# A change to a kernel

A Trainium2 kernel in raw Bass. Each change is traced through the code before it is run; then its result is given, and at the end why.

## The inputs

From the reference program:

~~~python
kernel_name = 'mk_flamingo_gated_d1_seqx_r4_f0c29f'
~~~

The reference program's inputs, by name, type and shape:

~~~text
x: float32 [64, 128, 512]
ctx_2048: float32 [64, 128, 512]
g_xattn: float32 [1]
g_ffn: float32 [1]
L0_xattn_Wh: float32 [4, 128, 128]
L0_xattn_wg_w: float32 [512, 512]
L0_xattn_wo_w: float32 [512, 512]
L0_xattn_gn_gamma: float32 [512]
L0_xattn_gn_beta: float32 [512]
L0_ffn_gate_w: float32 [1408, 512]
L0_ffn_up_w: float32 [1408, 512]
L0_ffn_down_w: float32 [512, 1408]
L0_ffn_gate_s: float32 [1408]
L0_ffn_up_s: float32 [1408]
L0_ffn_down_s: float32 [512]
~~~

## The kernel

This version passes the check below. Parts that the changes do not touch are left out, as marked.

~~~python
import numpy as np
import concourse.bass as bass
from concourse import mybir
from contextlib import ExitStack
B, S, D, H, HD, NI = 64, 128, 512, 4, 128, 11
INTER = NI * 128
NG = B // 4
LATE = B - 4
NS = 8
NP = (NG - NS) // 2
SEMAPHORES = (
# ... lines 12 to 18 stand in the diff
    + ["p1", "p2", "p3", "p4", "p5", "p6", "p7", "p1c", "p5c", "sa", "sb", "oph", "hsh"]
    + ["sand", "opt", "opl", "oplp", "hsl", "u2", "c12", "c21", "c22", "ha", "hb"]
# ... lines 21 to 27 stand in the diff
        self.engine, self.s, self.seen = engine, s, {}
    def wait_ge(self, name, value):
        if self.seen.get(name, 0) < value:
            self.seen[name] = value
            self.engine.wait_ge(self.s[name], value)
def ctl(g, h):
    return 4 * g + h - 1
# ... lines 35 to 41 stand in the diff
    return len(PARTS) * m + n + 1
# ... lines 43 to 48 left out
def gated_layer(nc, x, ctx_t, wh, wh_t, wg, wo, gate_t, up_t, down_t, cols, rows, decay, eye, out):
    f32, f32r, u32, i32 = mybir.dt.float32, mybir.dt.float32r, mybir.dt.uint32, mybir.dt.int32
# ... lines 51 to 53 left out
    stack = ExitStack()
    with stack:
        def sb(name, shape, dt=f32):
            return stack.enter_context(nc.sbuf_tensor(name, shape, dt))
        def f(ap):
            return ap.bitcast(f32)
        at = {}
        def placed(name, shape, dt=f32):
            at[name] = -(-nc.sbuf_base // 32) * 32
            return sb(name, shape, dt)
        def over(name, base, kib, shape, dt=f32):
            return nc.alloc_sbuf_tensor_at(name, shape, dt, offset=at[base] + int(1024 * kib))
# ... lines 66 to 68 left out
        wgs = [xreg[:, 2048 * i:2048 * i + 2048].rearrange("p (k n) -> p k n", k=4) for i in range(2)]
# ... lines 70 to 74 left out
        tbuf = misc[:, 0:1024].rearrange("p (t n) -> p t n", t=2)
        wyt = [placed(f"wyt{i}", [128, 4, 256], f32r) for i in range(2)]
        turned = [placed(f"turned{i}", [128, 4, 256]) for i in range(2)]
        down = xreg[:, 0:NI * 512].rearrange("p (i n) -> p i n", i=NI)
        a_sb = [placed(f"a{i}", [128, 512], f32r) for i in range(2)]
        xbuf = placed("xbuf", [128, 2, 512])
# ... lines 81 to 86 left out
        xnt = [[part(16 * b + 8 * i, 512, k=4) for i in range(2)] for b in range(2)]
# ... lines 88 to 101 left out
        xr = placed("xr", [128, 8, 512])
# ... lines 103 to 110 stand in the diff
        mv = sb("mv", [128, 8, 2])
        rs = sb("rs", [128, 8])
        st2 = sb("st2", [128, 4, 6])
        mv2 = sb("mv2", [128, 8, 2])
# ... lines 115 to 126 stand in the diff
        fb = over("fb", "reg", 60, [128, 2, 4, 256])
        hall = over("hall", "reg", 0, [128, NI, 1024])
        hsp = [[over(f"hsp{b}{part}", "wyt0", 11 * b + 5.5 * part, [128, NI, 128], f32r) for part in range(2)] for b in range(2)]
        wbuf = [over(f"wbuf{i}", *place, [128, 2, 7, 128], f32r) for i, place in enumerate((("reg", 52), ("raw", 0), ("xr", 0)))]
        p1b = [over(f"p1b{i}", "xn", 2 * i, [128, 512]) for i in range(2)]
# ... lines 132 to 138 stand in the diff
        ptb = stack.enter_context(nc.psum_tensor("ptb", [128, 4, 128], f32))
# ... lines 140 to 146 stand in the diff
        wy_s = nc.dram_tensor("wy_scratch", [2, 128, D], f32, kind="Internal").ap()
        x2_s = nc.dram_tensor("x2_scratch", [B // 2, 2, 128, D], f32, kind="Internal").ap()
# ... lines 149 to 170 left out
        def down_bank(t):
            if t < 4 * NS:
                return banks[2 * ((15 * (t // 4) + 11 + t % 4) % 2)]
            return py(t)
# ... lines 175 to 178 left out
        def bank_y(t):
            return of_ps(0, 1) if t in (1, 3) else ptb[:, :, :]
# ... lines 181 to 184 left out
        def pw(t):
            return pyb[:, :] if t < LATE else banks[2 + t % 2]
# ... lines 187 to 192 left out
        def wyt_of(t):
# ... lines 194 to 199 stand in the diff
            return x2t[i][:, :, 256 * (q % 2):256 * (q % 2) + 256]
        s = {name: stack.enter_context(nc.semaphore(f"s_{name}")) for name in SEMAPHORES}
        block = stack.enter_context(nc.Block())
        @block.sync
        def _(e):
# ... lines 205 to 219 left out
            def v_store(t):
                p.wait_ge("vev", t + 1)
# ... lines 222 to 228 stand in the diff
                at = 1408 * (c - 8) + 704 * half
                e.dma_start(stg[:, :], down_flat[:, at:at + 704]).then_inc(s["lowld"], 16)
            def v_load(q):
                if q >= 4:
                    p.wait_ge("vlop", q - 3)
                elif q:
                    p.wait_ge("vlo", q)
                else:
                    p.wait_ge("ctlo", ctl(NG - 1, 3))
# ... lines 238 to 252 stand in the diff
                else:
                    p.wait_ge("xn", 2 * q + 58)
# ... lines 255 to 260 left out
            def residual(q):
# ... lines 262 to 264 left out
                else:
                    p.wait_ge("wolo", 4)
                    p.wait_ge("alo", 1)
                e.dma_start(xr[:, 4 + 2 * (q % 2):6 + 2 * (q % 2), :], x1_s[:, 2 * q:2 * q + 2, :]).then_inc(s[f"res{q % 2}"], 16)
# ... lines 269 to 279 stand in the diff
            def sums_store(u):
                k, half = divmod(u, 2)
# ... lines 282 to 288 stand in the diff
                    e.dma_start(ws_s[:, :, k, o, :].rearrange("j p n -> p j n"),
                                src[row + 128 * k:row + 128 * k + 128, :].rearrange("p (j n) -> p j n", n=128)).then_inc(s["gst"], 16)
            def weights_in(n):
                if n < 3:
                    p.wait_ge("sst", 64)
                    p.wait_ge("gst", 96)
# ... lines 295 to 301 stand in the diff
                    p.wait_ge("x1s1", 16 * (B // 4))
# ... lines 303 to 305 left out
            def pair_in(q):
                p.wait_ge("x2s", 16 * (q - 1))
                if q < 2 * NS + 4:
                    p.wait_ge("wo", B)
                else:
                    p.wait_ge("opl", 5 * ((q - 2 * NS) // 4))
                to = fb if q % 4 < 2 else fa
                blocks_in(x2_s[q], to[:, q % 2, :, :], "x2l")
            def blocks_in(scratch, dst, name):
                src = scratch.rearrange("t (u r) (c a j) -> a r c (t u) j", u=4, c=4, a=4)
# ... lines 316 to 326 stand in the diff
# ... lines 327 to 335 left out
            e.dma_start(xr[:, 7, :].rearrange("p (h n) -> p h n", h=4), wh.rearrange("h d e -> d h e")).then_inc(s["whr2"], 16)
            ct_load(0, 0)
            x_load(2)
# ... lines 339 to 345 stand in the diff
# ... lines 346 to 349 left out
                if g < 12:
                    if g >= 8:
                        p.wait_ge(f"scr{g % 2}", 16 * (g // 2))
                    src, dst, _ = chunks[g]
# ... lines 354 to 401 left out
# ... lines 402 to 411 stand in the diff
# ... lines 412 to 416 left out
            for g in range(NS):
                for step in range(15):
# ... lines 419 to 426 left out
# ... lines 427 to 451 stand in the diff
                            for q in range(4):
                                pair_in(2 * NS + q)
# ... lines 454 to 457 left out
            out_store(2 * NS - 1)
            for m in range(NP):
# ... lines 460 to 468 stand in the diff
                        residual(q)
                        residual(q + 1)
                    if n and j and n + 2 < NI * NP:
# ... lines 472 to 477 stand in the diff
# ... lines 478 to 487 left out
        def _(e):
# ... lines 489 to 515 left out
            def v_hi(q):
# ... lines 517 to 523 left out
                e.copy(vs_of(q)[0], raw[:, 0:2, :]).then_inc(s["vhi"])
            def wo_hi(k):
# ... lines 526 to 545 stand in the diff
                e.copy(x2_pair(q, 0), turned[1][:, :, :]).then_inc(s["tb2h"])
# ... lines 547 to 651 left out
            p.wait_ge("cols", 16)
# ... lines 653 to 663 stand in the diff
            x2_hi(1)
            w_out(LATE + 3)
# ... lines 666 to 676 stand in the diff
                    if step < 11:
                        silu(g, step)
# ... lines 679 to 686 stand in the diff
            for m in range(NP):
# ... lines 688 to 704 left out
        def _(e):
# ... lines 706 to 723 left out
                e.tensor_tensor(xt_to(t, 1), bank_x(t), f(xt_to(t, 0)), ALU.subtract).then_inc(s["tbxe"])
# ... lines 725 to 732 left out
                e.tensor_tensor(wgs[1][:, k, :], tmp[:, k, :], f(wgs[0][:, k, :]), ALU.subtract).then_inc(s["wglo"])
# ... lines 734 to 741 left out
            def low_bits(src, name):
                p.wait_ge("ones", 3)
                for other, count in checks.items():
                    p.wait_ge(other, count)
                width = src.shape[-1]
                e.scalar_tensor_tensor(lowacc[:, 0:width], src.bitcast(u32), 0xFFF, lowacc[:, 0:width],
                                       ALU.bitwise_and, ALU.bitwise_or).then_inc(s[name])
                checks[name] += 1
            def low_weights(c, half):
# ... lines 751 to 753 left out
                else:
                    p.wait_ge("lowld", 16 * (2 * c + half - 15))
                    low_bits(stg[:, :], "and")
# ... lines 757 to 763 stand in the diff
            def wo_lo(k):
# ... lines 765 to 806 stand in the diff
                p.wait_ge("tg", 1)
                e.scalar_tensor_tensor(xr[:, t % 4, :], py(t), tg[:, 0:1], xr[:, t % 4, :], ALU.mult, ALU.add).then_inc(s["x1"])
            def stats2(t):
                p.wait_ge("x1", t + 1)
                e.bn_stats(st2[:, t % 4, :], xr[:, t % 4, :]).then_inc(s["st2"])
                p.wait_ge("st2", t + 1)
                e.bn_aggr(mv2[:, t % 8, :], st2[:, t % 4, :]).then_inc(s["mv2"])
            def norm2(t):
# ... lines 815 to 823 stand in the diff
            def x2_lo(t):
                p.wait_ge("tb2h", t + 1)
                e.tensor_tensor(x2_to(t, 1), bank_y(t), f(x2_to(t, 0)), ALU.subtract).then_inc(s["tb2e"])
            def x2_blocks(t):
                p.wait_ge("xn2", t + 1)
                if t >= 6:
                    p.wait_ge("x2s", 16 * (t // 2 - 2))
                e.transpose(xbuf[:, t % 2, :], xn[:, t % 2, :]).then_inc(s["x2b"])
# ... lines 832 to 920 left out
            def hidden(g, j):
# ... lines 922 to 924 left out
                e.scalar_tensor_tensor(tmp[:, m % 3, :], banks[2 * (n % 2) + 1], colsb[:, NI + j:NI + j + 1], tmp[:, m % 3, :],
                                       ALU.mult, ALU.mult).then_inc(s["h"])
            def finish(t):
# ... lines 928 to 934 stand in the diff
                e.tensor_tensor(xr[:, 4 + t % 4, :], xr[:, 4 + t % 4, :], yb, ALU.add).then_inc(s["of"])
# ... lines 936 to 1020 left out
            e.scalar_tensor_tensor(xr[:, 7, :], xr[:, 7, :], -1.0, xr[:, 7, :], ALU.mult, ALU.max).then_inc(s["ad"])
            p.wait_ge("ad", 2)
            e.tensor_scalar(a_sb[0][:, :], xr[:, 7, :], 1.0, None, ALU.max).then_inc(s["ahi"])
# ... lines 1024 to 1027 left out
            e.tensor_copy(flag[:, :], ptb[0:1, 0, 0:1]).then_inc(s["flag"])
            wo_lo(0)
            wo_lo(1)
# ... lines 1031 to 1052 stand in the diff
            norm2(0)
# ... lines 1054 to 1064 left out
            x2_lo(2)
# ... lines 1066 to 1076 stand in the diff
                        hidden(g, step - 1)
                    if step == 0 and g:
# ... lines 1079 to 1085 stand in the diff
                    if g == NS - 1 and step >= 11:
# ... lines 1087 to 1109 stand in the diff
                            stats2(t + 1)
            for m in range(NP):
# ... lines 1112 to 1122 left out
                    hidden_b(n)
# ... lines 1124 to 1132 stand in the diff
            p = Program(e, s)
            powers = [0]
            def power(dst, var, eps, name):
# ... lines 1136 to 1151 stand in the diff
                    p.wait_ge("v", 4 * g - 4)
# ... lines 1153 to 1156 left out
            def v_pair_lo(q):
                p.wait_ge("vhi", q + 1)
# ... lines 1159 to 1176 stand in the diff
            def p15(n):
# ... lines 1178 to 1192 left out
                e.tensor_tensor(hid[1][:, m % 11, :], tmp[:, m % 3, :], f(hid[0][:, m % 11, :]), ALU.subtract).then_inc(s["hlo"])
# ... lines 1194 to 1227 left out
            y_rstd(3)
            rstd2(0)
# ... lines 1230 to 1252 stand in the diff
            for m in range(NP):
# ... lines 1254 to 1262 left out
        def _(e):
            p = Program(e, s)
            def three(dst, lhs, rhs, k, n):
                for i, (a, b) in enumerate(((0, 0), (0, 1), (1, 0))):
                    last = e.matmul(dst, lhs[a], rhs[b], start=(k == 0 and i == 0), stop=(k == n - 1 and i == 2))
                return last
            def four(bank, src):
                for k in range(4):
                    last = e.transpose(bank[:, k, :], src[:, 128 * k:128 * k + 128], ident[:, :])
                return last
# ... lines 1273 to 1285 left out
            def v(t, half):
# ... lines 1287 to 1295 left out
                for h in (2 * half, 2 * half + 1):
                    for n, (i, q) in enumerate(((0, 0), (1, 0), (0, 1))):
                        last = e.matmul(ps[t % 2][:, h, :, :], ct[g % 2][i][:, h, 128 * b:128 * b + 128],
                                        wh_and_z(q, h, b), start=(n == 0), stop=(n == 2))
# ... lines 1300 to 1308 stand in the diff
                    p.wait_ge("vev", B)
# ... lines 1310 to 1337 stand in the diff
                    p.wait_ge("tbwe", t + 3)
# ... lines 1339 to 1394 left out
            def seven(exact, n):
# ... lines 1396 to 1417 left out
# ... lines 1418 to 1424 stand in the diff
# ... lines 1425 to 1453 left out
            def first_groups(exact):
                for g in range(NS):
                    for step in range(15):
# ... lines 1457 to 1463 stand in the diff
                            up_mm(exact, g, step)
# ... lines 1465 to 1468 left out
            wt = xr[:, 6, :].rearrange("p (h n) -> p h n", h=4)
            for h in range(4):
                last = e.matmul(pz[0][:, 128 * h:128 * h + 128], wt[:, h, :], wt[:, h, :], start=True, stop=True)
# ... lines 1472 to 1517 left out
# ... lines 1518 to 1532 stand in the diff
# ... lines 1533 to 1554 left out
def kernel(x, ctx_2048, g_xattn, g_ffn, L0_xattn_Wh, L0_xattn_wg_w, L0_xattn_wo_w, L0_xattn_gn_gamma, L0_xattn_gn_beta,
# ... lines 1556 to 1560 left out
    def laid(a):
        return _np.ascontiguousarray(a)
    c = {k: _np.asarray(v) for k, v in dict(
        x=x, ctx=ctx_2048, gx=g_xattn, gf=g_ffn, wh=L0_xattn_Wh, wg=L0_xattn_wg_w, wo=L0_xattn_wo_w,
        gamma=L0_xattn_gn_gamma, beta=L0_xattn_gn_beta, gw=L0_ffn_gate_w, uw=L0_ffn_up_w, dw=L0_ffn_down_w,
        gs=L0_ffn_gate_s, us=L0_ffn_up_s, ds=L0_ffn_down_s).items()}
    arrays = {
# ... lines 1568 to 1573 left out
        "in_gate_t": laid(c["gw"].T),
        "in_up_t": laid(c["uw"].T),
# ... lines 1576 to 1583 stand in the diff
    nc = _bacc.Bacc("TRN2", target_bir_lowering=False, num_devices=1, dynamic_dma_scratch_size=256)
    args = [nc.dram_tensor(n, a.shape, _mybir.dt.from_np(a.dtype), kind="ExternalInput").ap() for n, a in arrays.items()]
# ... lines 1586 to 1589 left out
~~~

## The check

Each version is built for the chip and then run in the instruction-level simulator with its race detector on. The run must end, and the outputs must be finite and agree with the reference within bounds. A version can fail by a data race, a semaphore race, a deadlock, NaN or inf, wrong values, a read of memory that it has not written, or a refusal by the build. The simulator fills memory that was never written with NaN and refuses most reads of bytes that still belong to an earlier tile.

## Change 1, to the kernel above

~~~diff
--- before.py
+++ after.py
@@ -12,7 +12,7 @@
     ["xf", "eye", "whr", "whr2", "wgr", "cols", "rows", "dec", "wor", "wor3", "dld", "outb", "lowld", "vld"]
     + [f"xl{i}" for i in range(4)]
     + [f"{name}{i}" for name in ("ct", "vst", "wst", "wl", "xa", "x1s", "res", "out") for i in range(2)]
-    + ["wys0", "wys1", "wyl", "x2s", "x2l"]
+    + ["wys", "wyl", "x2s", "x2l"]
     + ["scr0", "scr1", "wld0", "wld1"]
     + ["ones", "eps", "rs", "rs2", "cthi", "ctlo", "sadd", "p15"]
     + ["wq0", "wq1", "wq2", "sst", "gst"]
@@ -21,7 +21,7 @@
     + ["G", "tbx", "tbw", "tb2", "z", "v", "w", "lows", "o", "wo", "gm", "um", "dn"]
     + ["tbxh", "tbwh", "tb2h", "Ghi", "whhi", "cthf", "zhi", "wghi", "vev", "wev", "vhi", "wohi", "tg", "si", "hhi"]
     + ["st", "mv", "xn", "tbxe", "tbwe", "tb2e", "Glo", "whlo", "ctlf", "zlo", "wglo", "acc", "and", "low", "lowm"]
-    + ["ad", "ahi", "alo", "flag", "vlo", "vlop", "wolo", "y1", "y2", "wy", "wylo", "wyb", "x2b", "x1", "st2", "mv2", "xn2", "ds", "h", "hlo"]
+    + ["ad", "ahi", "alo", "flag", "vlo", "vlop", "wolo", "nm", "nr", "aff", "wm", "wylo", "wyb", "x2b", "x1", "st2", "mv2", "nm2", "xn2", "ds", "h", "hlo"]
     + ["oe", "of"])
 class Program:
     def __init__(self, engine, s):
@@ -35,7 +35,7 @@
 def first_step(q):
     return 7 * (q - 3) // 2 + 1 if q > 2 else -2
 def pieces(n):
-    return [(q, n - first_step(q)) for q in range(2, B // 2) if 0 <= n - first_step(q) <= 12]
+    return [(q, n - first_step(q)) for q in range(2, B // 2) if 0 <= n - first_step(q) <= 11]
 PARTS = [(0, 0, 5), (1, 0, 5), (0, 5, 9), (1, 5, 9), (0, 9, NI), (1, 9, NI)] + [(i, *part) for i in range(2, 8) for part in ((0, 5), (5, NI))]
 def parts_with(m, i, unit):
     n = [k for k, (tile, first, end) in enumerate(PARTS) if tile == i and first <= unit < end][0]
@@ -103,8 +103,9 @@
         xn = placed("xn", [128, 2, 512])
         tmp = sb("tmp", [128, 4, 512])
         raw = placed("raw", [128, 4, 512])
-        colsb = sb("colsb", [128, 2 * NI + 2])
-        rowsb = sb("rowsb", [128, 3, 512])
+        colsb = sb("colsb", [128, 2 * NI + 10])
+        ds = sb("ds", [128, 512])
+        nbuf = placed("nbuf", [128, 2, 512])
         ident = sb("ident", [128, 128])
         tg = sb("tg", [128, 2])
         st = sb("st", [128, 4, 6])
@@ -115,12 +116,13 @@
         rs2 = sb("rs2", [128, 8])
         lowm = sb("lowm", [128, 1])
         ones = sb("ones", [128, 1])
-        nhalf = sb("nhalf", [128, 1])
+        nhalf = sb("nhalf", [128, 2])
+        nm = sb("nm", [128, 8])
+        nm2 = sb("nm2", [128, 8])
         flag = sb("flag", [1, 1], i32)
-        gamma, beta, ds = rowsb[:, 0, :], rowsb[:, 1, :], rowsb[:, 2, :]
         yb = tmp[:, 3, :]
-        sums = over("sums", "wyt0", 0, [128, 6, 4, 128])
-        lowacc = over("lowacc", "wyt0", 12, [128, 768], u32)
+        sums = [over(f"sums{i}", "wyt0", 12 * i, [128, 6, 4, 128]) for i in range(2)]
+        lowacc = over("lowacc", "nbuf", 0, [128, 768], u32)
         units = [("gate", 4 * i) for i in range(11)] + [("reg", 68 + 4 * i) for i in range(3)]
         oper = [[over(f"op{i}{part}", *units[2 * i + part], [128, 2, 512], f32r) for part in range(2)] for i in range(7)]
         fa = over("fa", "reg", 44, [128, 2, 4, 256])
@@ -132,7 +134,7 @@
         p5b = [over(f"p5b{i}", "misc", 2 * i, [128, 512]) for i in range(2)]
         u2b = over("u2b", "reg", 80, [128, 512])
         c12b = over("c12b", "reg", 82, [128, 512])
-        c22b, c21b = gamma, beta
+        c22b, c21b = nbuf[:, 0, :], nbuf[:, 1, :]
         ps = [stack.enter_context(nc.psum_tensor(f"ps{i}", [128, 4, 2, 128], f32)) for i in range(2)]
         banks = [p[:, 2 * i:2 * i + 2, :, :].rearrange("p a b n -> p (a b n)") for p in ps for i in range(2)]
         po = stack.enter_context(nc.psum_tensor("po", [128, 2, 2, 256], f32))
@@ -140,7 +142,7 @@
         pyb = stack.enter_context(nc.psum_tensor("pyb", [128, 512], f32))
         pz = [po[:, i, :, :].rearrange("p a n -> p (a n)") for i in range(2)]
         v_s = nc.dram_tensor("v_scratch", [128, B, D], f32, kind="Internal").ap()
-        w_s = nc.dram_tensor("w_scratch", [128, B, D], f32, kind="Internal").ap()
+        w_s = nc.dram_tensor("w_scratch", [NG, 128, 4, 512], f32, kind="Internal").ap()
         gate_s = nc.dram_tensor("gate_scratch", [D, INTER], f32, kind="Internal").ap()
         up_s = nc.dram_tensor("up_scratch", [D, INTER], f32, kind="Internal").ap()
         down_s = nc.dram_tensor("down_scratch", [INTER, D], f32, kind="Internal").ap()
@@ -194,6 +196,10 @@
             if t in (1, 3):
                 return wyt_first
             return [w[:, :, 128 * (t % 2):128 * (t % 2) + 128] for w in wyt]
+        def wt_of(q):
+            return xbuf[:, :, :].rearrange("p t (k n) -> p (t k) n", n=256) if q == 1 else raw[:, 2:4, :].rearrange("p t (k n) -> p (t k) n", n=256)
+        def tile_of(pair, t):
+            return pair[:, :, 128 * (t % 2):128 * (t % 2) + 128]
         def wo_from(k):
             return xr[:, 4 + k, :] if k < 3 else stg[:, 0:512]
         def x2_pair(q, i):
@@ -222,7 +228,7 @@
                 e.dma_start(v_s[:, t, :], tmp[:, 2 + t % 2, :]).then_inc(s[f"vst{t % 2}"], 16)
             def w_store(t):
                 p.wait_ge("wev", t + 1)
-                e.dma_start(w_s[:, t, :], tmp[:, t % 2, :]).then_inc(s[f"wst{t % 2}"], 16)
+                e.dma_start(w_s[t // 4, :, t % 4, :], tmp[:, t % 2, :]).then_inc(s[f"wst{t % 2}"], 16)
             def low_load(c, half):
                 n = 2 * c + half
                 p.wait_ge("and", n)
@@ -238,15 +244,19 @@
                 p.wait_ge("vst0", 16 * (q + 1))
                 p.wait_ge("vst1", 16 * (q + 1))
                 e.dma_start(raw[:, 0:2, :], v_s[:, 2 * q:2 * q + 2, :]).then_inc(s["vld"], 16)
-            def w_load(t):
-                if t >= 6:
-                    p.wait_ge("wyb", t - 5)
-                elif t >= 2:
-                    p.wait_ge("tbw", t - 1)
-                else:
+            def w_load(q):
+                if q == 0:
                     p.wait_ge("ctlo", ctl(NG - 1, 3))
-                p.wait_ge(f"wst{t % 2}", 16 * (t // 2 + 1))
-                e.dma_start(raw[:, 2 + t % 2, :], w_s[:, t, :]).then_inc(s[f"wl{t % 2}"], 16)
+                elif q == 1:
+                    p.wait_ge("sst", 64)
+                    p.wait_ge("sand", 16)
+                elif q == 2:
+                    p.wait_ge("tbwe", 2)
+                else:
+                    p.wait_ge("wylo", q - 2)
+                p.wait_ge("wst0", 32 * (q // 2 + 1))
+                p.wait_ge("wst1", 32 * (q // 2 + 1))
+                e.dma_start(wt_of(q), w_s[q // 2, :, :, 256 * (q % 2):256 * (q % 2) + 256]).then_inc(s[f"wl{q % 2}"], 16)
             def x_again(q):
                 if q >= 2:
                     p.wait_ge(f"x1s{q % 2}", 16 * (q // 2))
@@ -269,11 +279,11 @@
             def out_store(q):
                 p.wait_ge("of", 2 * q + 2)
                 e.dma_start(out_v[:, 2 * q:2 * q + 2, :], xr[:, 4 + 2 * (q % 2):6 + 2 * (q % 2), :]).then_inc(s[f"out{q % 2}"], 16)
-            def wy_out(t):
-                p.wait_ge("wyb", t - 3)
-                if t >= 6:
-                    p.wait_ge("wyl", 64 * (t // 2 - 2))
-                e.dma_start(wy_s[t % 2], tbuf[:, t % 2, :]).then_inc(s[f"wys{t % 2}"], 16)
+            def y_out(q):
+                p.wait_ge("wyb", 2 * q - 2)
+                if q > 2:
+                    p.wait_ge("wyl", 64 * (q - 2))
+                e.dma_start(wy_s.rearrange("t p n -> p t n"), tbuf).then_inc(s["wys"], 16)
             def x2_out(q):
                 p.wait_ge("x2b", 2 * q - 2)
                 e.dma_start(x2_s[q].rearrange("t p n -> p t n"), xbuf[:, :, :]).then_inc(s["x2s"], 16)
@@ -282,7 +292,7 @@
                 j0, j1 = ((0, 6), (6, 11))[half]
                 p.wait_ge("sadd", 4 * u + 4)
                 e.dma_start(ws_s[j0:j1, :, k, S1:S4 + 1, :].rearrange("j p o n -> p j (o n)"),
-                            sums[:, 0:j1 - j0, :, :].rearrange("p j o n -> p j (o n)")).then_inc(s["sst"], 16)
+                            sums[u % 2][:, 0:j1 - j0, :, :].rearrange("p j o n -> p j (o n)")).then_inc(s["sst"], 16)
             def weights_copy(o):
                 src, row = {G1: (gate_s, 0), G2: (gate_s, 256), U2: (up_s, 256)}[o]
                 for k in range(2):
@@ -295,7 +305,7 @@
                 if n == 0:
                     p.wait_ge("o", B // 2)
                 if n == 1:
-                    p.wait_ge("wyb", B - 4)
+                    p.wait_ge("wylo", B // 2 - 2)
                     p.wait_ge("vlop", B // 2 - 3)
                 if n == 2:
                     p.wait_ge("x1s0", 16 * (B // 4))
@@ -316,11 +326,9 @@
                 for a in range(4):
                     to = dst[32 * a:32 * a + 32, :, :].rearrange("r c (x j) -> r c x j", j=32)
                     e.dma_start(to, src[a]).then_inc(s[name], 16)
-            def wy_in(q):
-                p.wait_ge("wys0", 16 * (q - 1))
-                p.wait_ge("wys1", 16 * (q - 1))
-                if q > 2:
-                    p.wait_ge("wylo", q - 2)
+            def y_in(q):
+                p.wait_ge("wys", 16 * (q - 1))
+                p.wait_ge(*(("wm", q + 2) if q > 2 else ("wm", 4)))
                 blocks_in(wy_s, turned[0], "wyl")
             def x2_in(q):
                 p.wait_ge("x2s", 16 * (q - 1))
@@ -339,7 +347,7 @@
             e.dma_start(tmp[:, :, :], wg.rearrange("(k p) n -> p k n", p=128)).then_inc(s["wgr"], 16)
             x_load(3)
             e.dma_start(colsb[:, :], cols).then_inc(s["cols"], 16)
-            e.dma_start(rowsb[:, :, :], rows).then_inc(s["rows"], 16)
+            e.dma_start(ds[:, :], rows).then_inc(s["rows"], 16)
             for g in range(NG):
                 more = g + 1 < NG
                 if g in (7, 9, 11, 13):
@@ -402,10 +410,6 @@
             w_store(LATE)
             w_store(LATE + 1)
             w_store(LATE + 2)
-            w_load(2)
-            w_load(3)
-            w_load(4)
-            w_load(5)
             w_store(LATE + 3)
             v_load(3)
             p.wait_ge("scr0", 96)
@@ -427,25 +431,21 @@
                     if g == 0 and 5 <= step < 8:
                         weights_copy((G1, G2, U2)[step - 5])
                     for q, piece in pieces(15 * g + step):
-                        if piece == 12:
+                        if piece == 11:
                             x2_out(q)
                             x1_store(q)
                         if piece == 3:
-                            wy_out(2 * q)
-                            if q + 1 < B // 2:
-                                w_load(2 * q + 2)
+                            y_out(q)
+                            y_in(q)
                         if piece == 2 and q + 2 < B // 2:
                             v_load(q + 2)
                         if piece == 4:
-                            wy_out(2 * q + 1)
-                            if q + 1 < B // 2:
-                                w_load(2 * q + 3)
-                            wy_in(q)
-                        if piece == 6:
+                            w_load(q)
+                        if piece == 5:
                             x_again(q)
-                    if g + 1 < NS and step == (9 if g else 11):
+                    if g + 1 < NS and step == (9 if g else 10):
                         x2_in(2 * g + 2)
-                    if g + 1 < NS and step == (12 if g else 14):
+                    if g + 1 < NS and step == (12 if g else 13):
                         x2_in(2 * g + 3)
                     if g == NS - 1:
                         if step == 5:
@@ -460,9 +460,6 @@
                 q = 2 * NS + 4 * m
                 for j in range(NI):
                     n = NI * m + j
-                    if j == 3 and m + 1 < NP:
-                        for i in range(4):
-                            pair_in(q + 4 + i)
                     if j == 2 and m:
                         out_store(q - 1)
                     if j == 6:
@@ -472,6 +469,8 @@
                         weights_in(n + 2)
                     if j == NI - 1 and m + 1 < NP:
                         weights_in(n + 3)
+                    if j in (2, 4, 6, 8) and m + 1 < NP:
+                        pair_in(q + 3 + j // 2)
                 out_store(q)
                 residual(q + 2)
                 out_store(q + 1)
@@ -526,20 +525,53 @@
                 p.wait_ge("wor" if k < 3 else "wor3", 16)
                 p.wait_ge("v", B - 4)
                 e.copy(wos[0][k], wo_from(k)).then_inc(s["wohi"])
+            def y_normal(t):
+                p.wait_ge("o", t // 2 + 1)
+                p.wait_ge("nm", t + 1 if t < 4 else t // 2 + 3)
+                p.wait_ge("mv", B + t // 2 * 2 + 2)
+                if t >= 6:
+                    p.wait_ge("wyb", t - 5)
+                elif t >= 2:
+                    p.wait_ge("tbw", t - 1)
+                e.activation(nbuf[:, t % 2, :].rearrange("p (a n) -> p a n", a=2), po[:, :, t % 2, :], ACT.Identity,
+                             bias=nm[:, t % 8:t % 8 + 1], scale=rs[:, t % 8:t % 8 + 1]).then_inc(s["nr"])
+            def affine(dst, src):
+                for k in range(4):
+                    last = e.activation(dst[:, k, :], src[:, k, :], ACT.Identity, bias=colsb[:, 2 * NI + 6 + k:2 * NI + 7 + k],
+                                        scale=colsb[:, 2 * NI + 2 + k:2 * NI + 3 + k])
+                last.then_inc(s["aff"])
+            def y_affine(t):
+                p.wait_ge("cols", 16)
+                p.wait_ge("tbw", t + 1)
+                if t >= 2:
+                    p.wait_ge("wm", t - 1)
+                affine(tile_of(turned[0], t), bank_y(t))
+            def y_pair_affine(q):
+                p.wait_ge("wyl", 64 * (q - 1))
+                affine(turned[0], turned[0])
             def wy_hi(t):
-                p.wait_ge("tbw", t + 1)
+                p.wait_ge("wm", t + 1)
                 if t == 1:
                     p.wait_ge("w", LATE)
                 elif t:
                     p.wait_ge("wo", {2: 1, 3: 2}.get(t, t))
-                e.copy(wyt_of(t)[0][:, :, :], bank_y(t)).then_inc(s["tbwh"])
+                e.copy(wyt_of(t)[0][:, :, :], tile_of(wt_of(t // 2), t)).then_inc(s["tbwh"])
+            def norm2_pair(q):
+                for t in (2 * q, 2 * q + 1):
+                    p.wait_ge("nm2", q - 1)
+                    if t >= 6:
+                        p.wait_ge("x2b", t - 5)
+                    else:
+                        p.wait_ge("tb2", t - 1)
+                    e.activation(xn[:, t % 2, :], xr[:, t % 4, :], ACT.Identity, bias=nm2[:, t % 8:t % 8 + 1],
+                                 scale=rs2[:, t % 8:t % 8 + 1]).then_inc(s["xn2"])
             def x2_hi(t):
                 p.wait_ge("tb2", t + 1)
                 e.copy(x2_to(t, 0), bank_y(t)).then_inc(s["tb2h"])
             def wy_pair_hi(q):
-                p.wait_ge("wyl", 64 * (q - 1))
+                p.wait_ge("wm", q + 3)
                 p.wait_ge("wo", 2 * q if q > 2 else 3)
-                e.copy(wyt[0][:, :, :], turned[0][:, :, :]).then_inc(s["tbwh"])
+                e.copy(wyt[0][:, :, :], wt_of(q)).then_inc(s["tbwh"])
             def x2_pair_hi(q):
                 p.wait_ge("x2l", 64 * (q - 1))
                 p.wait_ge("um", 11 * (q // 2))
@@ -653,11 +685,19 @@
             e.activation(tg[:, :], colsb[:, 2 * NI:2 * NI + 2], ACT.Tanh).then_inc(s["tg"])
             v_hi(1)
             w_out(LATE)
+            y_normal(0)
+            y_normal(1)
             w_out(LATE + 1)
             w_out(LATE + 2)
+            y_affine(0)
+            y_affine(1)
             wy_hi(0)
+            y_normal(2)
             wy_hi(1)
+            y_normal(3)
+            y_affine(2)
             wy_hi(2)
+            y_affine(3)
             wy_hi(3)
             v_hi(2)
             x2_hi(0)
@@ -666,11 +706,13 @@
             x2_hi(2)
             x2_hi(3)
             v_hi(3)
+            y_normal(4)
+            y_normal(5)
             for g in range(NS):
                 for step in range(15):
                     if 1 <= step <= 11:
                         hidden_hi(11 * g + step - 1)
-                    if g + 1 < NS and step == (11 if g else 12):
+                    if g + 1 < NS and step == 11:
                         x2_pair_hi(2 * g + 2)
                     if g + 1 < NS and step == (13 if g else 14):
                         x2_pair_hi(2 * g + 3)
@@ -679,8 +721,15 @@
                     for q, piece in pieces(15 * g + step):
                         if piece == 0 and q + 1 < B // 2:
                             v_hi(q + 1)
+                        if piece == 1:
+                            y_normal(2 * q)
+                            y_normal(2 * q + 1)
+                        if piece == 5:
+                            y_pair_affine(q)
                         if piece == 6:
                             wy_pair_hi(q)
+                        if piece == 9:
+                            norm2_pair(q)
                     if g == NS - 1 and step >= 11:
                         for k in ((0, 1, 2), (3,), (4, 5), (6,))[step - 11]:
                             operand_hi(0, k)
@@ -757,7 +806,7 @@
             def low_sums(u, quarter):
                 p.wait_ge("sadd", 4 * u + 4)
                 n = (768, 640)[u % 2]
-                low_bits(sums[:, :, :, :].rearrange("p j o n -> p (j o n)")[:, n * quarter:n * quarter + n], "sand")
+                low_bits(sums[u % 2][:, :, :, :].rearrange("p j o n -> p (j o n)")[:, n * quarter:n * quarter + n], "sand")
             def v_lo(q):
                 p.wait_ge("vhi", q + 1)
                 e.tensor_tensor(vs_of(q)[1], raw[:, 0:2, :], f(vs_of(q)[0]), ALU.subtract).then_inc(s["vlo"])
@@ -765,42 +814,33 @@
                 p.wait_ge("wohi", k + 1)
                 p.wait_ge("v", B)
                 e.tensor_tensor(wos[1][k], wo_from(k), f(wos[0][k]), ALU.subtract).then_inc(s["wolo"])
-            def halves(ap):
-                return ap.rearrange("p (a n) -> p a n", a=2)
             def y_stats(t):
                 p.wait_ge("o", t // 2 + 1)
                 e.bn_stats(st[:, t % 4, :], po[:, :, t % 2, :]).then_inc(s["st"])
                 p.wait_ge("st", B + t + 1)
                 e.bn_aggr(mv[:, t % 8, :], st[:, t % 4, :]).then_inc(s["mv"])
             yb_read = [("vst1", 16 * (B // 2))]
-            def y_to(t):
-                return yb if t < 4 else tbuf[:, t % 2, :]
-            def y_scaled(t):
-                p.wait_ge("mv", B + t + 1)
-                p.wait_ge("rows", 16)
-                if t < 4:
-                    p.wait_ge(*yb_read[0])
-                    yb_read[0] = ("wy", t + 1)
-                elif t < 6:
+            def y_blocks(t):
+                p.wait_ge("nr", t + 1)
+                if t >= 6:
+                    p.wait_ge("wys", 16 * (t // 2 - 2))
+                else:
                     p.wait_ge("alo", 1)
                     p.wait_ge("wolo", 4)
-                else:
-                    p.wait_ge(f"wys{t % 2}", 16 * (t // 2 - 2))
-                e.scalar_tensor_tensor(halves(y_to(t)), po[:, :, t % 2, :], mv[:, t % 8, 0:1], halves(gamma), ALU.subtract,
-                                       ALU.mult).then_inc(s["y1"])
-            def y_second(t):
-                p.wait_ge("y1", t + 1)
-                p.wait_ge("rs", B + t + 1)
-                e.scalar_tensor_tensor(y_to(t), y_to(t), rs[:, t % 8:t % 8 + 1], beta, ALU.mult, ALU.add).then_inc(s["y2"])
-                p.wait_ge("y2", t + 1)
-                p.wait_ge(f"wl{t % 2}", 16 * (t // 2 + 1))
-                e.tensor_tensor(raw[:, 2 + t % 2, :], raw[:, 2 + t % 2, :], y_to(t), ALU.mult).then_inc(s["wy"])
+                e.transpose(tbuf[:, t % 2, :], nbuf[:, t % 2, :]).then_inc(s["wyb"])
+            def wy_mul(t):
+                p.wait_ge("aff", t + 1)
+                p.wait_ge(f"wl{t // 2 % 2}", 16)
+                wt = tile_of(wt_of(t // 2), t)
+                e.tensor_tensor(wt, wt, tile_of(turned[0], t), ALU.mult).then_inc(s["wm"])
+            def wy_pair_mul(q):
+                p.wait_ge("aff", q + 3)
+                p.wait_ge(f"wl{q % 2}", 16 * (q // 2 + 1))
+                e.tensor_tensor(wt_of(q), wt_of(q), turned[0][:, :, :], ALU.mult).then_inc(s["wm"])
             def wy_lo(t):
                 p.wait_ge("tbwh", t + 1)
-                e.tensor_tensor(wyt_of(t)[1][:, :, :], bank_y(t), f(wyt_of(t)[0][:, :, :]), ALU.subtract).then_inc(s["tbwe"])
-            def wy_blocks(t):
-                p.wait_ge("wy", t + 1)
-                e.transpose(tbuf[:, t % 2, :], raw[:, 2 + t % 2, :]).then_inc(s["wyb"])
+                e.tensor_tensor(wyt_of(t)[1][:, :, :], tile_of(wt_of(t // 2), t), f(wyt_of(t)[0][:, :, :]),
+                                ALU.subtract).then_inc(s["tbwe"])
             def x1(t):
                 p.wait_ge("wo", t + 1)
                 p.wait_ge(f"xa{t // 2 % 2}", 16 * (t // 4 + 1))
@@ -815,9 +855,7 @@
                 p.wait_ge("rs2", t + 1)
                 p.wait_ge("mv2", t + 1)
                 p.wait_ge("x1", t + 1)
-                if t >= 6:
-                    p.wait_ge("x2b", t - 5)
-                elif t >= 2:
+                if t >= 2:
                     p.wait_ge("tb2", t - 1)
                 e.tensor_scalar(xn[:, t % 2, :], xr[:, t % 4, :], mv2[:, t % 8, 0:1], rs2[:, t % 8:t % 8 + 1],
                                 ALU.subtract, ALU.mult).then_inc(s["xn2"])
@@ -928,7 +966,7 @@
                 p.wait_ge("dn", t + 1)
                 p.wait_ge("ds", 1)
                 p.wait_ge(*yb_read[0])
-                e.tensor_tensor(yb, down_bank(t), ds, ALU.mult).then_inc(s["oe"])
+                e.tensor_tensor(yb, down_bank(t), ds[:, :], ALU.mult).then_inc(s["oe"])
                 yb_read[0] = ("of", t + 1)
                 p.wait_ge("oe", t + 1)
                 p.wait_ge(f"res{t // 2 % 2}", 16 * (t // 4 + 1))
@@ -1031,22 +1069,18 @@
             v_lo(1)
             y_stats(0)
             y_stats(1)
-            y_scaled(0)
-            y_second(0)
-            y_scaled(1)
             wo_lo(2)
             wo_lo(3)
-            y_second(1)
+            wy_mul(0)
+            wy_mul(1)
             wy_lo(0)
             y_stats(2)
             y_stats(3)
-            y_scaled(2)
             wy_lo(1)
-            y_second(2)
+            wy_mul(2)
             x1(0)
-            y_scaled(3)
             wy_lo(2)
-            y_second(3)
+            wy_mul(3)
             stats2(0)
             x1(1)
             wy_lo(3)
@@ -1066,11 +1100,9 @@
             x2_lo(3)
             p.wait_ge("rows", 16)
             p.wait_ge("tg", 1)
-            e.tensor_scalar(ds, ds, tg[:, 1:2], None, ALU.mult).then_inc(s["ds"])
+            e.tensor_scalar(ds[:, :], ds[:, :], tg[:, 1:2], None, ALU.mult).then_inc(s["ds"])
             y_stats(4)
-            y_scaled(4)
             y_stats(5)
-            y_scaled(5)
             for g in range(NS):
                 for step in range(15):
                     if 1 <= step <= 11:
@@ -1079,7 +1111,7 @@
                         finish(4 * g - 1)
                     if step >= 12:
                         finish(4 * g + step - 12)
-                    if g + 1 < NS and step == (11 if g else 12):
+                    if g + 1 < NS and step == 11:
                         x2_pair_lo(2 * g + 2)
                     if g + 1 < NS and step == (13 if g else 14):
                         x2_pair_lo(2 * g + 3)
@@ -1087,23 +1119,20 @@
                         prepare(0, step - 11)
                     for q, piece in pieces(15 * g + step):
                         t = 2 * q
-                        if piece == 11:
+                        if piece == 10:
+                            x2_blocks(t)
                             x2_blocks(t + 1)
-                        if piece == 10:
-                            norm2(t)
-                            norm2(t + 1)
-                            x2_blocks(t)
-                        if piece in (2, 3):
-                            y_second(t + piece - 2)
-                            wy_blocks(t + piece - 2)
+                        if piece == 6:
+                            wy_pair_mul(q)
+                        if piece == 2:
+                            y_blocks(t)
+                            y_blocks(t + 1)
+                        if piece == 0:
+                            y_stats(t)
+                            y_stats(t + 1)
                     for q, piece in pieces(15 * g + step):
                         t = 2 * q
-                        if piece in (0, 1):
-                            y_stats(t + piece)
-                            y_scaled(t + piece)
-                    for q, piece in pieces(15 * g + step):
-                        t = 2 * q
-                        if piece == 9:
+                        if piece == 8:
                             x1(t)
                             stats2(t)
                             x1(t + 1)
@@ -1124,9 +1153,9 @@
                 c21(n)
                 hidden_a(n)
                 for i in range(7):
+                    finish(t + i)
                     if m + 1 < NP:
                         prepare_beside(m + 1, i)
-                    finish(t + i)
             finish(B - 1)
         @block.gpsimd
         def _(e):
@@ -1136,16 +1165,35 @@
                 e.tensor_scalar(dst, var, eps, None, ALU.add).then_inc(s["eps"])
                 powers[0] += 1
                 p.wait_ge("eps", powers[0])
-                e.tensor_tensor(dst, dst, nhalf[:, :], ALU.pow).then_inc(s[name])
+                e.tensor_tensor(dst, dst, nhalf[:, 0:dst.shape[-1]], ALU.pow).then_inc(s[name])
+            def minus_mean(dst, mean, std, name):
+                e.tensor_tensor(dst, mean, std, ALU.mult).then_inc(s["eps"])
+                powers[0] += 1
+                p.wait_ge("eps", powers[0])
+                e.tensor_scalar(dst, dst, -1.0, None, ALU.mult).then_inc(s[name])
             def rstd(t):
                 p.wait_ge("mv", t + 1)
                 power(rs[:, t % 8:t % 8 + 1], mv[:, t % 8, 1:2], 1e-5, "rs")
             def y_rstd(t):
                 p.wait_ge("mv", B + t + 1)
                 power(rs[:, t % 8:t % 8 + 1], mv[:, t % 8, 1:2], 1e-3, "rs")
+                p.wait_ge("rs", B + t + 1)
+                minus_mean(nm[:, t % 8:t % 8 + 1], mv[:, t % 8, 0:1], rs[:, t % 8:t % 8 + 1], "nm")
+            def y_rstd_pair(q):
+                i = 2 * q % 8
+                p.wait_ge("mv", B + 2 * q + 2)
+                power(rs[:, i:i + 2], mv[:, i:i + 2, 1], 1e-3, "rs")
+                p.wait_ge("rs", B + q + 3)
+                minus_mean(nm[:, i:i + 2], mv[:, i:i + 2, 0], rs[:, i:i + 2], "nm")
             def rstd2(t):
                 p.wait_ge("mv2", t + 1)
                 power(rs2[:, t % 8:t % 8 + 1], mv2[:, t % 8, 1:2], 1e-5, "rs2")
+            def rstd2_pair(q):
+                i = 2 * q % 8
+                p.wait_ge("mv2", 2 * q + 2)
+                power(rs2[:, i:i + 2], mv2[:, i:i + 2, 1], 1e-5, "rs2")
+                p.wait_ge("rs2", q + 3)
+                minus_mean(nm2[:, i:i + 2], mv2[:, i:i + 2, 0], rs2[:, i:i + 2], "nm2")
             def ct_split(g, h):
                 p.wait_ge(f"ct{h // 2}", 16 * (g + 1))
                 if g >= 2:
@@ -1159,18 +1207,19 @@
                 e.tensor_tensor(vs_of(q)[1], raw[:, 0:2, :], f(vs_of(q)[0]), ALU.subtract).then_inc(s["vlop"])
             def wy_pair_lo(q):
                 p.wait_ge("tbwh", q + 3)
-                e.tensor_tensor(wyt[1][:, :, :], turned[0][:, :, :], f(wyt[0][:, :, :]), ALU.subtract).then_inc(s["wylo"])
+                e.tensor_tensor(wyt[1][:, :, :], wt_of(q), f(wyt[0][:, :, :]), ALU.subtract).then_inc(s["wylo"])
             def weight_sums(n):
                 u, o = divmod(n, 4)
                 k, half = divmod(u, 2)
                 cols = (slice(0, 768), slice(768, INTER))[half]
                 g1, g2, u1, u2 = [f(w[:, i, cols]).rearrange("p (j n) -> p j n", n=128)
                                   for w, i in ((gate, k), (gate, 2 + k), (up, k), (up, 2 + k))]
-                to = [sums[:, 0:(6, 5)[half], o, :] for o in range(4)]
+                to = [sums[u % 2][:, 0:(6, 5)[half], o, :] for o in range(4)]
                 p.wait_ge("wld0", 32 * (k + 1))
                 p.wait_ge("wld1", 32 * (k + 1))
-                p.wait_ge("sst", 16 * u)
-                p.wait_ge("sand", 4 * u)
+                if u >= 2:
+                    p.wait_ge("sst", 16 * (u - 1))
+                    p.wait_ge("sand", 4 * (u - 1))
                 p.wait_ge("sadd", n)
                 x, y, op = ((u1, u2, ALU.add), (to[0], g1, ALU.subtract), (g1, u1, ALU.subtract), (g2, to[1], ALU.subtract))[o]
                 e.tensor_tensor(to[o], x, y, op).then_inc(s["sadd"])
@@ -1230,23 +1279,21 @@
             rstd2(1)
             rstd2(2)
             rstd2(3)
-            y_rstd(4)
-            y_rstd(5)
+            y_rstd_pair(2)
             v_pair_lo(3)
             for g in range(NS):
                 for step in range(15):
                     if 1 <= step <= 11:
                         hidden_lo(11 * g + step - 1)
                     for q, piece in pieces(15 * g + step):
-                        if piece in (0, 1):
-                            y_rstd(2 * q + piece)
+                        if piece == 0:
+                            y_rstd_pair(q)
                         if piece == 1 and q + 1 < B // 2:
                             v_pair_lo(q + 1)
                         if piece == 7:
                             wy_pair_lo(q)
-                        if piece == 9:
-                            rstd2(2 * q)
-                            rstd2(2 * q + 1)
+                        if piece == 8:
+                            rstd2_pair(q)
                     if g == NS - 1 and step == 11:
                         operand_lo(0, 1)
                         operand_lo(0, 2)
@@ -1300,9 +1347,8 @@
                 if half:
                     last.then_inc(s["v"])
             def w(t):
-                p.wait_ge("tbxe", t + 1)
+                p.wait_ge("tbxe", 4 * (t // 4) + 4)
                 if t:
-                    p.wait_ge("wglo", 4)
                     p.wait_ge("wev", t - (1 if t >= LATE else 0))
                 if t >= LATE:
                     p.wait_ge("acc", B)
@@ -1310,28 +1356,28 @@
                 for k in range(4):
                     if t == 0:
                         p.wait_ge("wglo", k + 1)
-                    last = three(pw(t), [q[:, k, 128 * (t % 4):128 * (t % 4) + 128] for q in xnt[t // 4 % 2]],
-                                 [q[:, k, :] for q in wgs], k, 4)
+                    last = three(pw(t), [q[:, k, 128 * (t % 4):128 * (t % 4) + 128] for q in wgs],
+                                 [q[:, k, :] for q in xnt[t // 4 % 2]], k, 4)
                 last.then_inc(s["w"])
             def o(q):
                 p.wait_ge(*(("vlo", q + 1) if q < 3 else ("vlop", q - 2)))
                 p.wait_ge("alo", 1)
                 if q:
-                    p.wait_ge("y1", 2 * q)
+                    p.wait_ge("nr", 2 * q)
                 for h in range(4):
                     last = three(po[:, h // 2, :, 128 * (h % 2):128 * (h % 2) + 128], [a[:, h, :] for a in a_parts],
                                  [b[:, :, 128 * h:128 * h + 128] for b in vs_of(q)], 0, 1)
                 last.then_inc(s["o"])
-            def wy_t(t):
-                p.wait_ge("wy", t + 1)
+            def y_t(t):
+                p.wait_ge("nr", t + 1)
                 if t == 0:
                     p.wait_ge("tbxe", B)
                 if t == 1:
                     p.wait_ge("vev", B)
                     p.wait_ge("acc", B)
                 if t in (2, 3):
-                    p.wait_ge("tbwe", t - 1)
-                four(bank_y(t), raw[:, 2 + t % 2, :]).then_inc(s["tbw"])
+                    p.wait_ge("aff", t - 1)
+                four(bank_y(t), nbuf[:, t % 2, :]).then_inc(s["tbw"])
             def x2_t(t):
                 p.wait_ge("xn2", t + 1)
                 if t < 2:
@@ -1418,7 +1464,7 @@
                 if n >= 2:
                     p.wait_ge("c21", n - 1)
                 else:
-                    p.wait_ge("y1", B)
+                    p.wait_ge("nr", B)
                 if j == 0:
                     p.wait_ge("opl", 5 * m + 3)
                 add(p6, S2, T2, 0, 2).then_inc(s["p6"])
@@ -1457,7 +1503,7 @@
                         for q, piece in pieces(15 * g + step):
                             if piece == 0:
                                 o(q)
-                            if piece == 9:
+                            if piece == 8:
                                 wo_mm(2 * q, range(4))
                                 wo_mm(2 * q + 1, range(4))
                         if step < 11:
@@ -1518,15 +1564,15 @@
             o(0)
             w(LATE + 1)
             w(LATE + 2)
-            wy_t(0)
+            y_t(0)
             o(1)
-            wy_t(1)
+            y_t(1)
             wo_mm(0, range(4))
             wo_mm(1, (0, 1))
-            wy_t(2)
+            y_t(2)
             wo_mm(1, (2, 3))
             wo_mm(2, (0, 1))
-            wy_t(3)
+            y_t(3)
             wo_mm(2, (2, 3))
             wo_mm(3, (0, 1))
             x2_t(0)
@@ -1576,8 +1622,9 @@
         "in_down_t": laid(c["dw"].T),
         "in_cols": laid(_np.concatenate([c["gs"].reshape(NI, 128).T, c["us"].reshape(NI, 128).T,
                                          _np.broadcast_to(c["gx"][0:1], (128, 1)),
-                                         _np.broadcast_to(c["gf"][0:1], (128, 1))], axis=1)),
-        "in_rows": laid(_np.broadcast_to(_np.stack([c["gamma"], c["beta"], c["ds"]]), (128, 3, D))),
+                                         _np.broadcast_to(c["gf"][0:1], (128, 1)),
+                                         c["gamma"].reshape(4, 128).T, c["beta"].reshape(4, 128).T], axis=1)),
+        "in_rows": laid(_np.broadcast_to(c["ds"], (128, D))),
         "in_decay": decay_t(),
         "in_eye": _np.eye(128, dtype=_np.float32),
     }
~~~

### Trace

1. The diff in order, without judgement.
- Semaphores: `wys` replaces `wys0/wys1`; `nm, nr, aff, wm, nm2` are added; `y1, y2, wy` go. `pieces` ends at 11.
- SBUF: `colsb` widens, `ds` and `nbuf` replace `rowsb`, `nhalf` widens, `nm`/`nm2` are new. `sums` becomes two buffers at `wyt0`+0 and +12 KiB, and `lowacc` moves onto `nbuf`. `c22b, c21b` become `nbuf` halves.
- DRAM: `w_s` becomes `[NG,128,4,512]`.
- Sync: `w_load` works by pair; `y_out`/`y_in` are new; `sums_store`, `weights_in(1)`, the x2 steps and `pair_in` shift.
- Scalar: `y_normal`, `affine`, `norm2_pair`.
- Vector: `y_blocks`, `wy_mul`, `wy_pair_mul`; `finish` goes before `prepare_beside`.
- GpSimd: pair rstd and `minus_mean`.
- PE: `w` swaps operands; `y_t`; `o` and p6 wait on `nr`; `wo_mm` runs at piece 8.
- Host: gamma and beta become columns.

2. Does the swapped `w(t)` give the layout that is loaded? `lhs` is `wgs[..., 128*(t%4):+128]` and `rhs` is all 512 tokens of `xnt`, so the output is [128 gate columns, 512 tokens], one bank. The store goes to `w_s[t//4, :, t%4, :]`. `w_load(q)` reads `[128,4,256]` at tokens `256*(q%2)`, and `wt_of` views `[128,2,512]` as `[128,4,256]`. Pair q=5 reads group 2, tokens 256 to 511, which are tiles 10 and 11. The group's last stores bring each `wst` to 32*(q//2+1), the value awaited.

3. `w` now reads all of `xnt`, not one column block. The input side waits `tbxe` 4*(t//4)+4, a full group. The reverse hazard is the copy that overwrites `xnt` for group g+2; its wait lies in left-out scalar lines. A transpose issued after the last `w` of the old group would order it through `tbx`, since matmuls complete in program order, but that issue order is not printed. This stays open.

4. Loads of w into `raw[:,2:4]`. `w_load(2)` waits `tbwe` 2, so tiles 0 and 1 are finished. `w_load(3)` waits `wylo` 1, which `wy_pair_lo(2)` gives; q=31 waits 29, given by pair 30. On `wl0`, q=0 is 16 and q=2 is 32, matching `16 * (q // 2 + 1)`. `weights_in(1)` waits `wylo` 30, the final value. Pair 1 goes to `xbuf`.

5. Memory under the sums: one is 6*4*128*4 = 12 KiB. From `wyt0`: wyt 8 KiB, turned 8, a 4, xbuf 4, total 24. So `sums[1]` covers `turned[1]`, `a_sb` and `xbuf`. `w_load(1)` waits `sst` 64 and `sand` 16, all stores and checks, before it writes `xbuf`. Who holds `a_sb[0]` back from the last store's read? The printed lines show only `p.wait_ge("ad", 2)`; the lines before are left out. The old code also wrote `wyt` over sums, so an upstream order after the last store must exist by `wy_hi(0)`, but its place is unseen. This remains open. For `weight_sums`, u=2 waits `sst` 16 and `sand` 4, and u=3 waits 32 and 8: exactly the uses of the same buffer.

6. `lowacc` takes 3 KiB of the 4 KiB `nbuf`. The first `y_normal(0)` needs `mv` B+2, which comes from vector work after the `flag` copy, itself the result of the low check. That orders the reuse.

7. PSUM `po`: scalar and vector reads of one bank at once would collide. `y_normal(t)` waits `mv` at `B + t // 2 * 2 + 2`, so both tiles' stats are finished; for t=0 it is B+2. `o(q)` waits `nr` 2q, both reads of the previous pair. No two engines meet there.

8. Normalising by hand. `y_normal(4)` waits `nm` 5: four singles plus `y_rstd_pair(2)`. t=62 waits 34 = 4+30. `nbuf` reuse: t=6 waits `wyb` 1, from `y_blocks(4)`; t=4 waits `tbw` 3, from `y_t(2)`. The `rs` waits, B+t+1 then B+q+3, match one increment per pair. Each `minus_mean` counts its `eps` increment in `powers`. `nhalf[:, 0:2]` needs both columns filled; the memset is unseen, so that cannot be closed.

9. Values: Identity with scale `rs` and bias -mean*rs gives (y-mean)*rs. After the transpose the channel is the partition of chunk k. Gamma is at 2*NI+2+k and beta at 2*NI+6+k; the host's `reshape(4, 128).T` puts them there, after the two scalars. Width 2*NI+10 fits. `in_rows` is [128,512], like `ds`.

10. First four tiles: `y_t(2)` waits `aff` 1 before overwriting `ptb`, and `y_t(3)` waits `aff` 2. `y_affine(2)` waits `wm` 1 before its half of `turned[0]`. `x2_t(0)` is covered if its printed `tbwe` 3 wait is the t<2 case: that implies `tbwh` 3, `wm` 3, `aff` 3.

11. The round trip: q=2 has `wyb` 2, `wys` 16, `wm` 4, `wyl` 64, `aff` 5, `wm` 5, `tbwh` 5, `wylo` 1. For q=31 `y_in` waits `wm` 33, which `wy_pair_mul(30)` gives, and `wys` 480. `y_blocks(62)` waits `wys` 464, from `y_out(30)`. `y_out` waits `wyl` for the previous pair before rewriting `wy_s`.

12. Can the closer schedule deadlock? `first_step` is -2, 1, 4, 8, 11 for q = 2 to 6. At n=4 sync's `y_in(3)` wants `wy_pair_mul(2)`, on vector at n=4; it needs `w_load(2)` (n=2) and `aff` (scalar n=3). At n=5 `w_load(3)` wants `wy_pair_lo(2)`, on GpSimd at n=5. `wy_pair_hi(3)` at n=7 wants `wo` 6, on PE at n=6. `x2_out(2)` is at n=9 and `x2_in(2)` at 10; pair 3 is at 12 and 13. The last piece is 99+11=110, below 120. Pieces -2 and -1 of q=2 are in the prologues. No cycle shows.

13. `norm2_pair` runs on scalar and reads `xr`. `x_again(q+2)` rewrites it: at n=9, q=2 piece 11 precedes q=4 piece 5 in the list, and `x2_out(2)` waits `x2b`, hence `xn2`. The other `xn` slot waits, `tb2` 3 for t=4 and `x2b` 1 for t=6, fit. `nm2` q-1 matches.

14. Tail: `pair_in` at j=2,4,6,8 gives q+4 to q+7, the same four. `finish` before `prepare_beside` moves evacuation earlier. p6 waits `nr` B. `finish(0)` waits `vst1` 512 for `yb`, since y no longer uses it. Space: about 6 KiB of rows swap for `ds` and `nbuf`, so growth is of the order of 100 bytes; no total can be formed.

15. Weighing: every printed count agrees. What stays open is `a_sb` under `sums[1]`, the `xnt` rewrite and the second column of `nhalf`, all in left-out lines; the first two would be data races. The riskiest new access whose guard is printed is `w_load(1)` into `xbuf`, closed by `p.wait_ge("sst", 64)` with `sand` 16. The forecast is a pass, with a data race as the main alternative.

Verdict before the run: it passes the check (chance of passing: 68 in 100).

### Result

The version passed the check. It also gave the right result on a Trainium2 chip.

## Why change 1 passed

A near version failed with a data race:

~~~text
PsumBankConflict: PSUM bank conflict (core 0): Activation READ(po) and the earlier DVE READ(po) both use PSUM bank 4, partitions 0-31, and nothing orders them: the earlier instruction is DVE instruction #445 and engine Activation is only synchronized with DVE instructions through #444.
Prior Instruction I-5150 : DVE BNStats out=[dt.float32@st_set+6:[[24, 128], [1, 6]]] in=[dt.float32@po_set+256:[[1024, 128], [512, 2], [1, 256]]]  update:S[s_st]++1
[cut]
~~~

From that version to this one:

~~~diff
--- before.py
+++ after.py
@@ -282,4 +282,6 @@
             def y_out(q):
                 p.wait_ge("wyb", 2 * q - 2)
+                if q > 2:
+                    p.wait_ge("wyl", 64 * (q - 2))
                 e.dma_start(wy_s.rearrange("t p n -> p t n"), tbuf).then_inc(s["wys"], 16)
             def x2_out(q):
@@ -527,4 +529,5 @@
                 p.wait_ge("o", t // 2 + 1)
                 p.wait_ge("nm", t + 1 if t < 4 else t // 2 + 3)
+                p.wait_ge("mv", B + t // 2 * 2 + 2)
                 if t >= 6:
                     p.wait_ge("wyb", t - 5)
~~~

The easiest place to break is `po`. `po[:, :, t % 2, :]` takes one half of both banks, so the even and odd tiles of a pair share banks. Vector reads them with `bn_stats` in `y_stats`; Scalar now reads them in `y_normal`. The Trainium skill's PSUM page says two engines on one bank and quadrant collide, reads against reads included, and the message applies that rule.

In `y_normal`, `nm` alone is too weak for tiles 0 and 2. `y_rstd(t)` waits only `mv` B+t+1, so `nm` 1 proves `y_stats(0)` and says nothing of `y_stats(1)`. The line `p.wait_ge("mv", B + t // 2 * 2 + 2)` raises this to B+2 for tile 0 and B+4 for tile 2. Later pairs have it through `y_rstd_pair`, which waits `mv` B+2q+2. In the other direction, `o(q)` waits `nr` 2q before the banks are rewritten.

The near version lacks that line. It also lacks the `wyl` wait in `y_out`, which applies only for q > 2 and guards the rewriting of `wy_s`, not `po`. Its message names a DVE BNStats at `po_set+256`, an odd tile, against an Activation read of `po` in bank 4, with Activation synchronised only through #444. That is likely `y_stats(1)` against `y_normal(0)`, #444 being the even tile's `bn_aggr`; the message does not print the Activation instruction. On a chip the skill's rule makes this a collision whenever the reads overlap; the near version there is not run.

The trace in hindsight. The forecast was right. Step 7 decided it: it cites the `mv` wait, B+2 for t=0, and `nr` 2q. Step 15 nevertheless ranks `w_load(1)` as the riskiest access, though the near version broke at `po`.

Step 12 is false in "Pieces -2 and -1 of q=2 are in the prologues": these are pieces 0 and 1, at steps -2 and -1, as `y_stats(4)`, `y_rstd_pair(2)` and `y_normal(4)` show. The other counts recompute.

Steps 3, 5 and 8 left open the `xnt` rewrite, `a_sb` under `sums[1]` and the second column of `nhalf`, all on left-out lines. The pass shows the checker found no fault there; the lines that order them stay unseen.

To carry over. When a second engine starts reading a PSUM bank, make its wait cover every access by the other engine to the same bank and quadrant that is not ordered after its read, not only the statistics of its own tile; check singly handled tiles apart from paired ones.
